# A change to a kernel

A Trainium2 kernel in Tile for eight cores. Each change is traced through the code before it is run; then its result is given, and at the end why.

## The inputs

The reference program's inputs, by name, type and shape, before any split over the cores:

~~~text
x: bfloat16 [3327, 256]
adj: bfloat16 [3327, 3327]
L0_gnn_W: bfloat16 [256, 256]
L0_gnn_b: bfloat16 [256]
L0_ffn_Wg: bfloat16 [8, 256]
L0_ffn_bg: bfloat16 [8]
L0_ffn_W1: bfloat16 [8, 1024, 256]
L0_ffn_b1: bfloat16 [8, 1024]
L0_ffn_W2: bfloat16 [8, 256, 1024]
L0_ffn_b2: bfloat16 [8, 256]
L1_gnn_W_proj: bfloat16 [256, 256]
L1_gnn_b_proj: bfloat16 [256]
L1_gnn_W_gcn: bfloat16 [256, 256]
L1_gnn_b_gcn: bfloat16 [256]
L1_ffn_router_w: bfloat16 [8, 256]
L1_ffn_w1: bfloat16 [8, 256, 256]
L1_ffn_b1: bfloat16 [8, 256]
L1_ffn_w2: bfloat16 [8, 256, 256]
L1_ffn_b2: bfloat16 [8, 256]
~~~

## The kernel

This version passes the check below.

~~~python
from contextlib import nullcontext
import concourse.bass as bass
import concourse.tile as tile
from concourse import mybir
_N_CORES = 8
BF = mybir.dt.bfloat16
F32 = mybir.dt.float32
F16 = mybir.dt.float16
U32 = mybir.dt.uint32
I32 = mybir.dt.int32
OP = mybir.AluOpType
AF = mybir.ActivationFunctionType
AX = mybir.AxisListType
N = 3327
D = 256
E = 8
HID = 1024
NT = 26
T = 416
CAP = 144
TOPK = 700
NS = E * CAP
NST = NS // 128
GROUP = [list(range(8))]
EPS = 1e-5
TW = (128, 128, 128, 32)
def input_shard_spec():
    core = ("core_a", "core_b", "hbm")
    return {
        "L0_ffn_W1": (core, None, None),
        "L0_ffn_W2": (core, None, None),
    }
def tiles_of(t):
    return t[:, 0:24, :].rearrange("p (r t) d -> p r t d", t=3)
def kernel(tc, ins, outs):
    from contextlib import ExitStack
    with ExitStack() as es:
        _kernel(tc, ins, outs, es)
def _kernel(tc, ins, outs, es):
    nc = tc.nc
    x, adj, out = ins["x"], ins["adj"], outs[0]
    V, S, G, PE, SP = nc.vector, nc.scalar, nc.gpsimd, nc.tensor, nc.sync
    pid = SP.partition_id()
    r_main = pid * 384
    r24 = pid * 16 + 3072
    r25 = pid * 16 + 3199
    from contextlib import ExitStack
    cst = es.enter_context(tc.sbuf_pool(name="cst", bufs=1))
    ps = es.enter_context(tc.psum_pool(name="ps", bufs=2))
    def sb(shape, dt, name, pool=None):
        return (pool or cst).tile(shape, dt, name=name)
    e0 = es.enter_context(ExitStack())
    p0 = e0.enter_context(tc.sbuf_pool(name="p0", bufs=1))
    anat = sb([128, 4, N], BF, "anat")
    w1n = sb([128, 8, D], BF, "w1n", p0)
    w2n = sb([128, 2, HID], BF, "w2n", p0)
    wt_own = sb([128, 4096], BF, "wt_own")
    xn = sb([128, NT, D], BF, "xn", p0)
    x_own = sb([128, 4, D], BF, "x_own")
    dummy = sb([128, 1], F32, "dummy")
    G.memset(dummy[:], 0.0)
    S.activation(dummy[:], dummy[:], AF.Gelu)
    V.memset(x_own[:, 3, :], 0.0)
    SP.dma_start(out=w1n[:], in_=ins["L0_ffn_W1"][0].rearrange("(t p) d -> p t d", p=128))
    SP.dma_start(out=x_own[:, 0:3, :], in_=x[bass.ds(r_main, 384), :].rearrange("(t p) d -> p t d", p=128))
    SP.dma_start(out=x_own[0:16, 3, :], in_=x[bass.ds(r24, 16), :])
    SP.dma_start(out=x_own[16:32, 3, :], in_=x[bass.ds(r25, 16), :])
    CH = [0, 7, 13, 20, 26]
    def load_adj(c):
        ca, cb = CH[c] * 128, (CH[c + 1] * 128 if c < 3 else N)
        return SP.dma_start(
            out=anat[:, 0:3, ca:cb], in_=adj[bass.ds(r_main, 384), ca:cb].rearrange("(t p) c -> p t c", p=128)
        )
    V.memset(anat[:, 3, :], 0.0)
    load_adj(0)
    SP.dma_start(out=anat[0:16, 3, :], in_=adj[bass.ds(r24, 16), :])
    SP.dma_start(out=anat[16:32, 3, :], in_=adj[bass.ds(r25, 16), :])
    load_adj(1)
    load_adj(2)
    sq = {}
    rows = {}
    small = sb([128, 128], BF, "small")
    sq["L0_gnn_W"] = sb([128, 2, D], BF, "w_l0")
    SP.dma_start(out=sq["L0_gnn_W"][:], in_=ins["L0_gnn_W"][:, :].rearrange("(k p) d -> p k d", p=128))
    rows["L0_gnn_b"] = sb([128, D], BF, "r_l0")
    G.memset(rows["L0_gnn_b"][:], 0.0)
    SP.dma_start(out=rows["L0_gnn_b"][0:1, :], in_=ins["L0_gnn_b"][:].rearrange("(o d) -> o d", o=1))
    SP.dma_start(out=small[0:64, :], in_=ins["L0_ffn_b1"][:, :].rearrange("e (t h) -> (e t) h", h=128))
    SP.dma_start(out=small[64:80, :], in_=ins["L0_ffn_b2"][:, :].rearrange("e (t h) -> (e t) h", h=128))
    SP.dma_start(out=small[80:96, :], in_=ins["L1_ffn_b1"][:, :].rearrange("e (t h) -> (e t) h", h=128))
    SP.dma_start(out=small[96:112, :], in_=ins["L0_ffn_Wg"][:, :].rearrange("e (t h) -> (e t) h", h=128))
    SP.dma_start(out=small[112:128, :], in_=ins["L1_ffn_router_w"][:, :].rearrange("e (t h) -> (e t) h", h=128))
    for n in ("L1_gnn_W_proj", "L1_gnn_W_gcn"):
        sq[n] = sb([128, 2, D], BF, "w_" + n)
        SP.dma_start(out=sq[n][:], in_=ins[n][:, :].rearrange("(k p) d -> p k d", p=128))
    for n, w in (("L0_ffn_bg", E), ("L1_gnn_b_proj", D), ("L1_gnn_b_gcn", D)):
        rows[n] = sb([128, w], BF, "r_" + n)
        G.memset(rows[n][:], 0.0)
        SP.dma_start(out=rows[n][0:1, :], in_=ins[n][:].rearrange("(o d) -> o d", o=1))
    b2l1 = sb([128, D], BF, "b2l1")
    G.memset(b2l1[:], 0.0)
    SP.dma_start(out=b2l1[0:8, :], in_=ins["L1_ffn_b2"][:, :])
    ident = sb([128, 128], BF, "ident")
    G.memset(ident[:], 0.0)
    G.affine_select(
        out=ident[:], in_=ident[:], compare_op=OP.not_equal, fill=1.0, base=0, pattern=[[-1, 128]], channel_multiplier=1
    )
    ones = sb([128, 128], BF, "ones")
    G.memset(ones[:], 1.0)
    ones32 = sb([128, 128], BF, "ones32")
    G.memset(ones32[:], 0.0)
    G.memset(ones32[0:32, :], 1.0)
    lstrict = sb([128, 128], BF, "lstrict")
    G.affine_select(
        out=lstrict[:], in_=ones[:], compare_op=OP.is_gt, fill=0.0, base=0, pattern=[[1, 128]], channel_multiplier=-1
    )
    iota_c = sb([128, CAP], BF, "iota_c")
    G.iota(iota_c[:], pattern=[[1, CAP]], base=-200, channel_multiplier=0, allow_small_or_imprecise_dtypes=True)
    iota8 = sb([128, 4, E], F32, "iota8")
    G.iota(iota8[:], pattern=[[0, 4], [1, E]], base=0, channel_multiplier=0, allow_small_or_imprecise_dtypes=True)
    sel = sb([128, E, 128], BF, "sel")
    G.memset(sel[:], 1.0)
    G.affine_select(
        out=sel[:], in_=sel[:], compare_op=OP.is_equal, fill=0.0, base=0,
        pattern=[[-1, E], [0, 128]], channel_multiplier=1,
    )
    def warm(n, rhs):
        wp = ps.tile([128, 512], F32, name="wp", tag="mm", bufs=4)
        w = rhs.shape[-1]
        for _ in range(n):
            PE.matmul(wp[:, 0:w], ident[:], rhs, start=True, stop=True)
    wsrc = sb([128, 256], BF, "wsrc", p0)
    V.memset(wsrc[:], 1.0)
    warm(20, wsrc[:])
    wt_all = sb([128, 8, 4096], BF, "wt_all")
    adjT = sb([128, NT, T], BF, "adjT", p0)
    filtT = sb([128, NT, T], BF, "filtT")
    m2w1 = sb([128, E, 2, D], BF, "m2w1")
    m2w2 = sb([128, E, 2, D], BF, "m2w2")
    x1 = sb([128, 4, D], F32, "x1")
    xk = sb([128, 4, D], BF, "xk")
    xb = sb([128, 4, D], BF, "xb")
    xkT = sb([128, 2, 512], BF, "xkT")
    smT = sb([128, 128], BF, "smT")
    smTf = sb([128, 96], F32, "smTf")
    G.memset(xb[:, 3, :], 0.0)
    sn = [0]
    def after(a, b):
        tc.add_manual_dep(
            a.ins, b.ins.name, mybir.DependencyInfo(mybir.DependencyClass.Sync, mybir.DependencyReason.DATA), reason="order"
        )
    def rsqrt(dst, var, n, fill=()):
        fill = list(fill)
        def other():
            if fill:
                fill.pop(0)()
        nw = sb([128, 3, 4], F32, f"nw{sn[0]}")
        sn[0] += 1
        v, y, t = nw[:, 0, 0:n], nw[:, 1, 0:n], nw[:, 2, 0:n]
        V.tensor_scalar(v, var, EPS, None, OP.add)
        other()
        V.tensor_scalar(y.bitcast(I32), v.bitcast(I32), -0.5, 1597463007.0, OP.mult, OP.add)
        other()
        for it in range(2):
            V.tensor_tensor(t, y, y, OP.mult)
            other()
            V.scalar_tensor_tensor(t, t, -0.5, v, OP.mult, OP.mult)
            other()
            V.scalar_tensor_tensor(dst if it == 1 else y, t, 1.5, y, OP.add, OP.mult)
            other()
        while fill:
            other()
    def moments():
        mv = sb([128, 4, 2], F32, f"mv{sn[0]}")
        rs = sb([128, 4], F32, f"rs{sn[0]}")
        nm = sb([128, 4], F32, f"nm{sn[0]}")
        st = sb([128, 4, 6], F32, f"st{sn[0]}")
        sn[0] += 1
        return mv, rs, nm, st
    def bn(m, src, tts):
        for tt in tts:
            V.bn_stats(m[3][:, tt, :], src[:, tt, :])
        for tt in tts:
            V.bn_aggr(m[0][:, tt, :], m[3][:, tt, :])
    def deviations(m, a, b, fill=()):
        rsqrt(m[1][:, a:b], m[0][:, a:b, 1], b - a, fill)
    def stats(src, a, b):
        m = moments()
        bn(m, src, range(a, b))
        deviations(m, a, b)
        return m
    def normalize(dst, src, m, tt):
        mv, rs, nm, _ = m
        if tt % 2 == 1:
            V.scalar_tensor_tensor(nm[:, tt : tt + 1], mv[:, tt, 0:1], -1.0, rs[:, tt : tt + 1], OP.mult, OP.mult)
        if tt % 2 == 0:
            return V.tensor_scalar(dst[:, tt, :], src[:, tt, :], mv[:, tt, 0:1], rs[:, tt : tt + 1], OP.subtract, OP.mult)
        else:
            return S.activation(dst[:, tt, :], src[:, tt, :], AF.Identity, scale=rs[:, tt : tt + 1], bias=nm[:, tt : tt + 1])
    def transposed(dst, src, tts, evac=None):
        for h in sorted({t // 2 for t in tts}):
            tt2 = [t for t in tts if t // 2 == h]
            n, c0 = len(tt2), tt2[0] * 128
            tp = ps.tile([128, 2, 256], BF, name="tp", tag="tp")
            for i, tt in enumerate(tt2):
                for k in range(2):
                    PE.transpose(tp[:, k, i * 128 : i * 128 + 128], src[:, tt, k * 128 : k * 128 + 128], ident[:])
            if evac is not None:
                evac(dst[:, :, c0 : c0 + n * 128], tp[:, :, 0 : n * 128])
            elif h == 0:
                V.tensor_copy(dst[:, :, c0 : c0 + n * 128], tp[:, :, 0 : n * 128])
            else:
                S.copy(dst[:, :, c0 : c0 + n * 128], tp[:, :, 0 : n * 128])
    def project(lhs, w, bias, tts, evac):
        for tt in tts:
            wd = TW[tt]
            pp = ps.tile([128, D], F32, name="pp", tag="mm", bufs=4)
            for k in range(2):
                PE.matmul(
                    pp[:], lhs[:, k, tt * 128 : tt * 128 + 128], w[:, k, :],
                    start=(k == 0), stop=(k == 1 and bias is None),
                )
            if bias is not None:
                PE.matmul(pp[:], ones[:], bias[:], start=False, stop=True)
            evac(tt, wd, pp[:wd, :])
    def agg_bank(name, tag, bufs):
        return [ps.tile([128, 512], F32, name=f"{name}{d}", tag=tag, bufs=bufs) for d in range(2)]
    def agg(acc, feat, mat, h, js, first=False, last=False):
        t0, t1 = (0, 256) if h == 0 else (256, T)
        js = list(js)
        for j in js:
            for d in range(2):
                ins_ = PE.matmul(
                    acc[d][:, 0 : t1 - t0], feat[:, j, d * 128 : d * 128 + 128], mat[:, j, t0:t1],
                    start=(first and j == js[0]), stop=(last and j == js[-1]),
                )
        return ins_.ins
    def agg_out(acc, dst, h):
        t0, t1 = (0, 256) if h == 0 else (256, T)
        V.tensor_copy(dst[:, 0, t0:t1], acc[0][:, 0 : t1 - t0])
        S.copy(dst[:, 1, t0:t1], acc[1][:, 0 : t1 - t0])
    zero_later = lambda: (V.memset(x1[:, 3, :], 0.0), V.memset(xkT[:, :, T:512], 0.0))
    m0 = stats(x_own, 0, 4)
    for tt in range(4):
        ready = normalize(xk, x_own, m0, tt)
    after(load_adj(3), ready)
    SP.dma_start(out=w2n[:], in_=ins["L0_ffn_W2"][0].rearrange("(k p) h -> p k h", p=128))
    with tc.collective(replica_groups=GROUP, shared_outs=[xn[:]], sems=1) as cc:
        (recv,) = cc.sems
        i0 = cc.remote_dma_broadcast_einops(
            tiles_of(xn), xk[:, 0:3, :], remote_sem=recv, repeat="R p t d -> S p R t d"
        )
        i1 = cc.remote_dma_broadcast_einops(
            xn[:, 24:26, :], xk[0:32, 3, :], remote_sem=recv, repeat="R (t p) d -> S (R p) t d", sizes={"t": 2}
        )
        cc.wait_inc(recv, i0 + i1, acquire=[xn[:]])
    for k in range(2):
        tp = ps.tile([128, 8, 128], BF, name="tp", tag="tp")
        for t in range(8):
            PE.transpose(tp[:, t, :], w1n[:, t, k * 128 : k * 128 + 128], ident[:])
        S.copy(wt_own[:, k * 1024 : k * 1024 + 1024].rearrange("p (t h) -> p t h", h=128), tp[:])
    def adj_pair(j, eng):
        tp = ps.tile([128, 2, T], BF, name="tpa", tag=("tp" if eng == 0 else "mm"), bufs=(2 if eng == 0 else 4))
        for i in range(2):
            c0 = (j + i) * 128 if j + i < 25 else 3199
            for tt in range(4):
                wd = TW[tt]
                PE.transpose(tp[:, i, tt * 128 : tt * 128 + wd], anat[:, tt, c0 : c0 + 128], ident[:, :wd])
        if j % 6 != 2:
            return S.copy(adjT[:, j : j + 2, :], tp[:]).ins
        else:
            V.tensor_copy(adjT[:, j : j + 2, :], tp[:])
    def relu_square(j):
        f, a_ = filtT[:, j : j + 2, :], adjT[:, j : j + 2, :]
        V.tensor_scalar(f, a_, 0.0, None, OP.max)
        V.tensor_tensor(f, f, a_, OP.mult)
    zero_later()
    def tanh_filter(j):
        S.activation(filtT[:, j : j + 2, :], filtT[:, j : j + 2, :], AF.Tanh)
    for q in range(0, 10):
        last = adj_pair(2 * q, q % 2)
        if q > 0:
            relu_square(2 * q - 2)
    relu_square(18)
    with tc.issue_after(last):
        for j in range(0, 16, 2):
            tanh_filter(j)
    accA = agg_bank("accA", "acc", 2)
    agg(accA, xn, adjT, 0, range(0, 20), first=True)
    for q in range(10, 13):
        adj_pair(2 * q, q % 2)
        relu_square(2 * q) if q < 12 else None
    V.memset(adjT[0:1, 25, :], 0.0)
    relu_square(24)
    for q in range(2):
        tp = ps.tile([128, 4, 2, 128], BF, name="tp", tag="tp")
        for t in range(4):
            for k in range(2):
                ht = 4 * q + t
                PE.transpose(tp[:, t, k, :], w2n[:, k, ht * 128 : ht * 128 + 128], ident[:])
        S.copy(
            wt_own[:, 2048 + q * 1024 : 3072 + q * 1024].rearrange("p (t h) -> p t h", h=256),
            tp[:].rearrange("p t k h -> p t (k h)"),
        )
    with tc.collective(replica_groups=GROUP, shared_outs=[wt_all[:]], sems=2) as cc:
        for q in range(2):
            dst = wt_all[:, :, q * 2048 : q * 2048 + 2048]
            inc = cc.remote_dma_broadcast_einops(
                dst, wt_own[:, q * 2048 : q * 2048 + 2048], remote_sem=cc.sems[q], repeat="R p f -> S p R f"
            )
            cc.wait_inc(cc.sems[q], inc, acquire=[dst])
    lastA = agg(accA, xn, adjT, 0, range(20, NT), last=True)
    tps = ps.tile([128, 128], BF, name="tps", tag="tp")
    PE.transpose(tps[:], small[:], ident[:])
    S.copy(smT[:], tps[:])
    S.copy(smTf[:], smT[:, 0:96])
    gsum = sb([128, 1, E], F32, "gsum")
    bgb = sb([128, 1, E], F32, "bgb")
    pm = ps.tile([128, 2, E], F32, name="pm", tag="mm", bufs=4)
    for k in range(2):
        PE.matmul(pm[:, 0, :], ones[:], smT[:, 96 + k : 112 : 2], start=(k == 0), stop=(k == 1))
    PE.matmul(pm[:, 1, :], ones[:], rows["L0_ffn_bg"][:], start=True, stop=True)
    S.copy(gsum[:, 0, :], pm[:, 0, :])
    S.copy(bgb[:, 0, :], pm[:, 1, :])
    aggT = xkT
    m1 = moments()
    def evac1(tt, wd, p):
        V.scalar_tensor_tensor(x1[:wd, tt, :], p, 0.0, x_own[:wd, tt, :], OP.max, OP.add)
        S.copy(xb[:wd, tt, :], x1[:wd, tt, :])
    agg_out(accA, aggT, 0)
    for j in (16, 18):
        tanh_filter(j)
    accB = agg_bank("accB", "mm", 4)
    with tc.issue_after(lastA):
        agg(accB, xn, adjT, 1, range(0, 10), first=True)
    project(aggT, sq["L0_gnn_W"], rows["L0_gnn_b"], (0, 1), evac1)
    bn(m1, x1, (0, 1))
    agg(accB, xn, adjT, 1, range(10, 18))
    pg = ps.tile([128, 4, E], F32, name="pg", tag="mm", bufs=4)
    def logits1(tts):
        transposed(xkT, xb, tts)
        for tt in tts:
            for k in range(2):
                PE.matmul(
                    pg[:, tt, :], xkT[:, k, tt * 128 : tt * 128 + 128], smT[:, 96 + k : 112 : 2], start=(k == 0), stop=(k == 1)
                )
    logits1((0, 1))
    agg(accB, xn, adjT, 1, range(18, NT), last=True)
    agg_out(accB, aggT, 1)
    project(aggT, sq["L0_gnn_W"], rows["L0_gnn_b"], (2, 3), evac1)
    bn(m1, x1, (2, 3))
    deviations(m1, 0, 4)
    logits1((2, 3))
    warm(9, xkT[:, 0, :])
    e0.close()
    p1 = es.enter_context(tc.sbuf_pool(name="p1", bufs=1))
    lg = sb([128, 4, E], F32, "lg", p1)
    mx = sb([128, 4, 8], F32, "mx", p1)
    ix = sb([128, 4, 8], U32, "ix", p1)
    ixf = sb([128, 4, 2], F32, "ixf", p1)
    o1 = sb([128, 4, E], F32, "o1", p1)
    o2 = sb([128, 4, E], F32, "o2", p1)
    mkb = sb([128, 4, E], BF, "mkb", p1)
    mkf = sb([128, 4, E], F32, "mkf", p1)
    dd = sb([128, 4, 1], F32, "dd", p1)
    c1 = sb([128, 4, 1], F32, "c1", p1)
    c2 = sb([128, 4, 1], F32, "c2", p1)
    cw = sb([128, 4, E], F32, "cw", p1)
    rk = sb([128, 4, E], F32, "rk", p1)
    def bc(t, a=0, b=4):
        return t.broadcast_to([128, b - a, E])
    def top2(a, b):
        for tt in range(a, b):
            V.max(mx[:, tt, :], lg[:, tt, :])
        for tt in range(a, b):
            V.max_index(ix[:, tt, :], mx[:, tt, :], lg[:, tt, :])
        V.tensor_copy(ixf[:, a:b, :], ix[:, a:b, 0:2])
        V.tensor_tensor(o1[:, a:b, :], iota8[:, a:b, :], bc(ixf[:, a:b, 0:1], a, b), OP.is_equal)
        V.tensor_tensor(o2[:, a:b, :], iota8[:, a:b, :], bc(ixf[:, a:b, 1:2], a, b), OP.is_equal)
    lb = sb([128, 4, E], F32, "lb", p1)
    V.tensor_tensor(lb[:], gsum[:].broadcast_to([128, 4, E]), bc(m1[0][:, :, 0:1]), OP.mult)
    V.tensor_tensor(lb[:], pg[:], lb[:], OP.subtract)
    V.tensor_tensor(lg[:], lb[:], bc(m1[1][:].unsqueeze(2)), OP.mult)
    V.tensor_tensor(lg[:], lg[:], bgb[:].broadcast_to([128, 4, E]), OP.add)
    top2(0, 4)
    V.tensor_tensor(mkb[:], o1[:], o2[:], OP.add)
    prk = ps.tile([128, 4, E], F32, name="prk", tag="mm", bufs=4)
    for tt in range(4):
        for u in range(tt):
            PE.matmul(prk[:, tt, :], ones[:], mkb[:, u, :], start=(u == 0), stop=False)
        PE.matmul(prk[:, tt, :], lstrict[:], mkb[:, tt, :], start=(tt == 0), stop=True)
    V.tensor_tensor(mkf[:], o1[:], o2[:], OP.add)
    V.scalar_tensor_tensor(rk[:], prk[:], -200.0, mkf[:], OP.add, OP.mult)
    for tt in range(4):
        ready = normalize(xk, x1, m1, tt)
    after(SP.dma_start(out=m2w1[:], in_=ins["L1_ffn_w1"][:, :, :].rearrange("e (k p) h -> p e k h", p=128)), ready)
    after(SP.dma_start(out=m2w2[:], in_=ins["L1_ffn_w2"][:, :, :].rearrange("e (k p) h -> p e k h", p=128)), ready)
    G.tensor_tensor(dd[:], mx[:, :, 0:1], mx[:, :, 1:2], OP.subtract)
    S.activation(c1[:], dd[:], AF.Tanh, scale=0.5)
    G.tensor_scalar(c2[:], c1[:], -0.5, 0.5, OP.mult, OP.add)
    G.tensor_scalar(c1[:], c1[:], 0.5, 0.5, OP.mult, OP.add)
    G.tensor_tensor(o1[:], o1[:], bc(c1[:]), OP.mult)
    G.tensor_tensor(o2[:], o2[:], bc(c2[:]), OP.mult)
    G.tensor_tensor(cw[:], o1[:], o2[:], OP.add)
    P = sb([128, 4, NS], BF, "P", p1)
    Pw = sb([128, 4, NS], BF, "Pw", p1)
    PT = sb([128, 4, 512], BF, "PT", p1)
    xg = sb([128, 2, NS], BF, "xg", p1)
    yT = sb([128, 2, NS], BF, "yT", p1)
    ys = wt_own[:, 0 : NST * D].rearrange("p (s d) -> p s d", d=D)
    junk = wt_own[:, NST * D : NST * D + N // 2 + 1]
    nz = sb([128, 8], F32, "nz")
    nzb = sb([128, E], BF, "nzb", p1)
    ovf = sb([128, 1], F32, "ovf")
    flag = sb([128, 1], I32, "flag")
    counts = sb([128, 2 * E], I32, "counts")
    def count_neighbours(q):
        a_ = anat[:, q // 2, :][:, (N // 2 + 1) * (q % 2) : min(N, (N // 2 + 1) * (q % 2 + 1))]
        V.tensor_scalar(junk[:, 0 : a_.shape[-1]], a_, 0.0, 0.0, OP.is_gt, OP.add, accum_out=nz[:, q : q + 1])
    def over_topk():
        V.tensor_tensor(nz[:, 0:4], nz[:, 0:8:2], nz[:, 1:8:2], OP.add)
        V.tensor_reduce(nz[:, 4:5], nz[:, 0:4], AX.X, OP.max)
        V.tensor_scalar(nzb[:], nz[:, 4:5].broadcast_to([128, E]), TOPK + 0.5, float(2 * CAP), OP.is_gt, OP.mult)
    def rare_flag():
        pf = ps.tile([128, 2, E], F32, name="pf", tag="mm", bufs=4)
        for u in range(4):
            PE.matmul(pf[:, 0, :], ones[:] if u < 3 else ones32[:], mkb[:, u, :], start=(u == 0), stop=(u == 3))
        PE.matmul(pf[:, 1, :], ones[:], nzb[:], start=True, stop=True)
        V.tensor_reduce(ovf[:], pf[:].rearrange("p a b -> p (a b)"), AX.X, OP.max)
        V.tensor_scalar(flag[:], ovf[:], CAP + 0.5, None, OP.is_gt)
        V.tensor_copy(counts[:], pf[:].rearrange("p a b -> p (a b)"))
    hp = es.enter_context(tc.sbuf_pool(name="hp", bufs=4))
    def select(e):
        es_ = slice(e * CAP, e * CAP + CAP)
        for tt in range(4):
            V.tensor_scalar(P[:, tt, es_], iota_c[:], rk[:, tt, e : e + 1], None, OP.is_equal)
    def weigh(e):
        es_ = slice(e * CAP, e * CAP + CAP)
        for tt in range(4):
            if e < 3:
                S.activation(Pw[:, tt, es_], P[:, tt, es_], AF.Copy, scale=cw[:, tt, e : e + 1])
            else:
                G.tensor_scalar(Pw[:, tt, es_], P[:, tt, es_], cw[:, tt, e : e + 1], None, OP.mult)
    def gather(e):
        es_ = slice(e * CAP, e * CAP + CAP)
        pq = ps.tile([128, 2, CAP], F32, name="pq", tag="mm", bufs=4)
        for d in range(2):
            for tt in range(4):
                PE.matmul(
                    pq[:, d, :], xk[:, tt, d * 128 : d * 128 + 128], P[:, tt, es_],
                    start=(tt == 0), stop=(tt == 3),
                )
        V.tensor_copy(xg[:, :, es_], pq[:])
    hTs = {}
    def ffn1(e, g):
        if g == 0:
            hTs[e] = hp.tile([128, 8, CAP], BF, name="hT")
        hT = hTs[e]
        W1T = wt_all[:, e, 0:2048].rearrange("p (k h) -> p k h", k=2)
        hts = range(3 * g, min(3 * g + 3, 8))
        ph = ps.tile([128, 3, CAP], F32, name="ph", tag="mm", bufs=4)
        for ht in hts:
            for k in range(2):
                PE.matmul(
                    ph[:, ht - 3 * g, :], W1T[:, k, ht * 128 : ht * 128 + 128], xg[:, k, e * CAP : e * CAP + CAP],
                    start=(k == 0), stop=(k == 1),
                )
        for ht in hts:
            b = smTf[:, e * 8 + ht : e * 8 + ht + 1]
            if g == 0:
                V.tensor_scalar(hT[:, ht, :], ph[:, ht - 3 * g, :], b, 0.0, OP.add, OP.max)
            else:
                S.activation(hT[:, ht, :], ph[:, ht - 3 * g, :], AF.Relu, bias=b)
    def ffn2(e):
        W2T = wt_all[:, e, 2048:4096].rearrange("p (t d) -> p t d", t=8)
        hT = hTs.pop(e)
        py = ps.tile([128, 2, CAP], F32, name="py", tag="mm", bufs=4)
        for d in range(2):
            for ht in range(8):
                PE.matmul(py[:, d, :], W2T[:, ht, d * 128 : d * 128 + 128], hT[:, ht, :], start=(ht == 0), stop=(ht == 7))
        for d in range(2):
            b = smTf[:, 64 + e * 2 + d : 64 + e * 2 + d + 1]
            if d == 0:
                V.tensor_scalar(yT[:, d, e * CAP : e * CAP + CAP], py[:, d, :], b, None, OP.add)
            else:
                S.activation(yT[:, d, e * CAP : e * CAP + CAP], py[:, d, :], AF.Identity, bias=b)
    sacc = []
    def slots(st):
        tp = ps.tile([128, 512], BF, name="tpp", tag="tp")
        for tt in range(4):
            PE.transpose(tp[:, tt * 128 : tt * 128 + 128], Pw[:, tt, st * 128 : st * 128 + 128], ident[:])
        V.tensor_copy(PT[:, st % 4, :], tp[:])
    def outputs(st):
        tp = ps.tile([128, D], BF, name="tpy", tag="tp")
        for d in range(2):
            PE.transpose(tp[:, d * 128 : d * 128 + 128], yT[:, d, st * 128 : st * 128 + 128], ident[:])
        S.copy(ys[:, st, :], tp[:])
    def scatter(st):
        if not sacc:
            sacc.extend(ps.tile([128, 2, D], F32, name=f"sa{h}", tag="acc") for h in range(2))
        last = st == NST - 1
        for tt in (0, 1, 2, 3) if st == 0 else (1, 0, 3, 2):
            PE.matmul(
                sacc[tt // 2][:, tt % 2, :], PT[:, st % 4, tt * 128 : tt * 128 + 128], ys[:, st, :],
                start=(st == 0 and tt % 2 == 0), stop=(last and tt % 2 == 0),
            )
    wpc = sb([128, 2, D], BF, "wpc", p1)
    bpb = sb([128, D], F32, "bpb", p1)
    def center_projection():
        pm = ps.tile([128, 2, D], F32, name="pm2", tag="mm", bufs=4)
        for k in range(2):
            PE.matmul(pm[:, 0, :], ones[:], sq["L1_gnn_W_proj"][:, k, :], start=(k == 0), stop=(k == 1))
        PE.matmul(pm[:, 1, :], ones[:], rows["L1_gnn_b_proj"][:], start=True, stop=True)
        for k in range(2):
            V.scalar_tensor_tensor(wpc[:, k, :], pm[:, 0, :], -1.0 / D, sq["L1_gnn_W_proj"][:, k, :], OP.mult, OP.add)
        V.tensor_copy(bpb[:], pm[:, 1, :])
    def rare_cases():
        wse = P[:].rearrange("p a b -> p (a b)")[:, 0:4096]
        sc = sb([128, 4, 2], F32, "sc", p1)
        sbias = sb([128, 10], F32, "sbias", p1)
        room = xg[:].rearrange("p a b -> p (a b)")
        Pe = room[:, 0:512].rearrange("p (t s) -> p t s", t=4)
        PTe = room[:, 512:1024]
        hTe = room[:, 1024:2048].rearrange("p (h t) -> p h t", h=8)
        yse = room[:, 2048:2304]
        wide = P[:].rearrange("p a b -> p (a b)")
        xge = wide[:, 4096:4352].rearrange("p (k s) -> p k s", k=2)
        yTe = wide[:, 4352:4608].rearrange("p (k s) -> p k s", k=2)
        Pwe = Pw[:, :, 0:128]
        V.scalar_tensor_tensor(rk[:], mkf[:], float(-CAP), rk[:], OP.mult, OP.add)
        with tc.For_i(0, -(-(T - CAP) // 128), 1) as r:
            with tc.For_i(0, E, 1) as e:
                count = nc.values_load(counts[0:1, bass.ds(e, 1)], min_val=0, max_val=T)
                with tc.If(count > r * 128 + CAP):
                    V.tensor_copy(wse, wt_all[:, bass.ds(e, 1), :].rearrange("p a b -> p (a b)"))
                    V.tensor_copy(sc[:, :, 0:1], rk[:, :, bass.ds(e, 1)])
                    V.tensor_copy(sc[:, :, 1:2], cw[:, :, bass.ds(e, 1)])
                    V.tensor_copy(sbias[:, 0:8], smTf[:, bass.ds(e * 8, 8)])
                    V.tensor_copy(sbias[:, 8:10], smTf[:, bass.ds(e * 2 + 64, 2)])
                    for tt in range(4):
                        V.tensor_scalar(Pe[:, tt, :], iota_c[:, 0:128], sc[:, tt, 0:1], None, OP.is_equal)
                        V.tensor_scalar(Pwe[:, tt, :], Pe[:, tt, :], sc[:, tt, 1:2], None, OP.mult)
                    pq = ps.tile([128, 2, 128], F32, name="pq", tag="mm", bufs=4)
                    for d in range(2):
                        for tt in range(4):
                            PE.matmul(
                                pq[:, d, :], xk[:, tt, d * 128 : d * 128 + 128], Pe[:, tt, :], start=(tt == 0), stop=(tt == 3)
                            )
                    V.tensor_copy(xge, pq[:])
                    W1T = wse[:, 0:2048].rearrange("p (k h) -> p k h", k=2)
                    W2T = wse[:, 2048:4096].rearrange("p (t d) -> p t d", t=8)
                    for ht in range(8):
                        ph = ps.tile([128, 128], F32, name="ph", tag="mm", bufs=4)
                        for k in range(2):
                            PE.matmul(ph[:], W1T[:, k, ht * 128 : ht * 128 + 128], xge[:, k, :], start=(k == 0), stop=(k == 1))
                        V.tensor_scalar(hTe[:, ht, :], ph[:], sbias[:, ht : ht + 1], 0.0, OP.add, OP.max)
                    for d in range(2):
                        py = ps.tile([128, 128], F32, name="py", tag="mm", bufs=4)
                        for ht in range(8):
                            PE.matmul(
                                py[:], W2T[:, ht, d * 128 : d * 128 + 128], hTe[:, ht, :], start=(ht == 0), stop=(ht == 7)
                            )
                        V.tensor_scalar(yTe[:, d, :], py[:], sbias[:, 8 + d : 9 + d], None, OP.add)
                    tp = ps.tile([128, 512], BF, name="tpp", tag="tp")
                    for tt in range(4):
                        PE.transpose(tp[:, tt * 128 : tt * 128 + 128], Pwe[:, tt, :], ident[:])
                    V.tensor_copy(PTe[:], tp[:])
                    tp = ps.tile([128, D], BF, name="tpy", tag="tp")
                    for d in range(2):
                        PE.transpose(tp[:, d * 128 : d * 128 + 128], yTe[:, d, :], ident[:])
                    V.tensor_copy(yse[:], tp[:])
                    for tt in range(4):
                        sx = ps.tile([128, D], F32, name="sx", tag="mm", bufs=4)
                        PE.matmul(sx[:], PTe[:, tt * 128 : tt * 128 + 128], yse[:], start=True, stop=True)
                        V.tensor_tensor(x1[: TW[tt], tt, :], sx[: TW[tt], :], x1[: TW[tt], tt, :], OP.add)
            V.scalar_tensor_tensor(rk[:], mkf[:], -128.0, rk[:], OP.mult, OP.add)
        crowded = nc.values_load(counts[0:1, E : E + 1], min_val=0, max_val=1 << 24)
        with tc.If(crowded > 0):
            largest_neighbours()
    def largest_neighbours():
        fv = wt_all[:, 0:2, :].rearrange("p a b -> p (a b)").bitcast(F32)[:, 0:N]
        wk = wt_all[:, 2:4, :].rearrange("p a b -> p (a b)").bitcast(F32)[:, 0:N]
        m8 = sb([128, 8], F32, "m8", p1)
        rounds = (TOPK + 7) // 8
        with tc.For_i(0, 4, 1) as tt:
            av = anat[:, bass.ds(tt, 1), :].rearrange("p a b -> p (a b)")
            V.tensor_scalar(fv, av, 0.0, None, OP.max)
            V.tensor_tensor(fv, fv, fv, OP.mult)
            S.activation(fv, fv, AF.Tanh)
            V.tensor_copy(wk, fv)
            with tc.For_i(0, rounds - 1, 1):
                V.max(m8[:], wk)
                V.match_replace(wk, m8[:], wk, -1.0)
            V.max(m8[:], wk)
            if TOPK % 8:
                V.memset(m8[:, TOPK % 8 : 8], -1.0)
            V.match_replace(wk, m8[:], wk, -1.0)
            V.scalar_tensor_tensor(av, wk, 0.0, fv, OP.is_lt, OP.mult)
        def refill(j, c0):
            tp = ps.tile([128, 4, 128], BF, name="tpk", tag="tp")
            for tt in range(4):
                PE.transpose(tp[:, tt, :], anat[:, tt, bass.ds(c0, 128)], ident[:])
            V.tensor_copy(filtT[:, bass.ds(j, 1), :].rearrange("p a b -> p (a b)"), tp[:].rearrange("p a b -> p (a b)")[:, 0:T])
        with tc.For_i(0, NT - 1, 1) as j:
            refill(j, j * 128)
        refill(NT - 1, 3199)
        V.memset(filtT[0:1, 25, :], 0.0)
    with tc.manual_schedule(engines={mybir.EngineType.PE, mybir.EngineType.Activation, mybir.EngineType.DVE}):
        select(0)
        gather(0)
        select(1)
        for g in range(3):
            ffn1(0, g)
        select(2)
        gather(1)
        for e in range(3):
            weigh(e)
        for i in range(E):
            slots(i)
            if i + 2 < E:
                gather(i + 2)
            if i + 1 < E:
                ffn1(i + 1, 0)
            if i == E - 1:
                rare_flag()
                slots(i + 1)
            if i > 0:
                outputs(i - 1)
            if i + 3 < E:
                select(i + 3)
                weigh(i + 3)
            if i + 1 < E:
                ffn1(i + 1, 1)
            if i > 0:
                scatter(i - 1)
            if i + 1 < E:
                ffn1(i + 1, 2)
            for q in range(8):
                if q % 6 + 1 == i:
                    count_neighbours(q)
            if i == 6:
                over_topk()
            if i == 4:
                center_projection()
            if 2 < i < 6:
                tanh_filter(14 + 2 * i)
            if i == E - 1:
                rare = nc.values_load(flag[0:1, 0:1], min_val=0, max_val=1)
            ffn2(i)
        with tc.If(rare > 0):
            rare_cases()
        for st in (NST - 2, NST - 1):
            outputs(st)
        for st in (NST - 2, NST - 1):
            scatter(st)
    def wt_view(e):
        v = wt_all[:, e : e + 2, :].rearrange("p a b -> p (a b)")
        return v[:, 0 : NT * D].rearrange("p (t d) -> p t d", d=D)
    spare = wt_all[:, 6:8, :].rearrange("p a b -> p (a b)")
    h2f = spare[:, 0:2048].bitcast(F32).rearrange("p (t d) -> p t d", d=D)
    h2o = spare[:, 2048:3072].rearrange("p (t d) -> p t d", d=D)
    oo = spare[:, 3072:4096].rearrange("p (t d) -> p t d", d=D)
    cbc = spare[:, 4096 : 4096 + E * T].rearrange("p (e t) -> p e t", t=T)
    h2a = wt_view(0)
    m2 = moments()
    def add_routed(tt):
        wd = TW[tt]
        V.tensor_tensor(x1[:wd, tt, :], sacc[tt // 2][:wd, tt % 2, :], x1[:wd, tt, :], OP.add)
        S.copy(xb[:wd, tt, :], x1[:wd, tt, :])
    def evac2(tt, wd, p):
        V.scalar_tensor_tensor(h2f[:wd, tt, :], p, m2[1][:wd, tt : tt + 1], bpb[:wd, :], OP.mult, OP.add)
        S.activation(h2o[:wd, tt, :], h2f[:wd, tt, :], AF.Tanh)
    ALL = {mybir.EngineType.PE, mybir.EngineType.Activation, mybir.EngineType.DVE}
    with tc.manual_schedule(engines=ALL):
        for tt in (0, 1):
            add_routed(tt)
        bn(m2, x1, (0, 1))
        transposed(xkT, xb, (0, 1), S.copy)
        deviations(
            m2, 0, 2, [
                lambda: add_routed(2), lambda: add_routed(3),
                lambda: bn(m2, x1, (2,)), lambda: bn(m2, x1, (3,)),
            ],
        )
        transposed(xkT, xb, (2, 3), S.copy)
        project(xkT, wpc, None, (0, 1), evac2)
        deviations(m2, 2, 4)
        project(xkT, wpc, None, (2, 3), evac2)
        warm(12, filtT[:, 0:2, :].rearrange("p a b -> p (a b)")[:, 0:512])
    def send_tokens(cc, dst, src, tt, sem):
        if tt < 3:
            d = tiles_of(dst)[:, :, tt, :]
            inc = cc.remote_dma_broadcast_einops(d, src[:, tt, :], remote_sem=sem, repeat="R p d -> S p R d")
        else:
            d = dst[:, 24:26, :]
            inc = cc.remote_dma_broadcast_einops(
                d, src[0:32, 3, :], remote_sem=sem, repeat="R (t p) d -> S (R p) t d", sizes={"t": 2}
            )
        return inc, d
    with tc.collective(replica_groups=GROUP, shared_outs=[h2a[:]], sems=4) as cc:
        for tt in range(4):
            inc, d = send_tokens(cc, h2a, h2o, tt, cc.sems[tt])
            cc.wait_inc(cc.sems[tt], inc, acquire=[d])
    aggT2 = sb([128, 2, 512], BF, "aggT2", p1)
    G.memset(aggT2[:, :, T:512], 0.0)
    order = [3 * r + tt for tt in range(3) for r in range(8)] + [24, 25]
    ex = sb([128, 4, E], F32, "ex", p1)
    cb = sb([128, 4, 128], BF, "cb", p1)
    G.memset(cb[:], 0.0)
    cT = sb([128, 512], BF, "cT", p1)
    oa = wt_view(2)
    def evac3(tt, wd, p):
        V.scalar_tensor_tensor(x1[:wd, tt, :], p, 0.0, x1[:wd, tt, :], OP.max, OP.add)
    def router(a, b):
        n = b - a
        pg = ps.tile([128, n, E], F32, name="pg2", tag="tp")
        for tt in range(a, b):
            for k in range(2):
                PE.matmul(
                    pg[:, tt - a, :], xkT[:, k, tt * 128 : tt * 128 + 128], smT[:, 112 + k : 128 : 2],
                    start=(k == 0), stop=(k == 1),
                )
        e_, q = ex[:, a:b, :], sb([128, 2, E], F32, f"q{a}", p1)
        u1, u2, mk = c1[:, a:b, :], c2[:, a:b, :], o1[:, a:b, :]
        def steps():
            yield V.tensor_copy(lg[:, a:b, :], pg[:])
            for tt in range(a, b):
                yield V.max(mx[:, tt, :], lg[:, tt, :])
            yield V.tensor_tensor(e_, lg[:, a:b, :], bc(mx[:, a:b, 0:1], a, b), OP.subtract)
            S.activation(e_, e_, AF.Tanh, scale=0.5)
            for tt in range(a, b):
                yield V.max_index(ix[:, tt, :], mx[:, tt, :], lg[:, tt, :])
            yield V.tensor_scalar(q[:], e_, -1.0, 1.0, OP.mult, OP.add)
            yield V.tensor_copy(ixf[:, a:b, :], ix[:, a:b, 0:2])
            yield V.reciprocal(q[:], q[:])
            yield V.tensor_tensor(mk, iota8[:, a:b, :], bc(ixf[:, a:b, 0:1], a, b), OP.is_equal)
            yield V.scalar_tensor_tensor(e_, e_, 1.0, q[:], OP.add, OP.mult)
            yield V.tensor_tensor(o2[:, a:b, :], iota8[:, a:b, :], bc(ixf[:, a:b, 1:2], a, b), OP.is_equal)
            yield V.tensor_reduce(u1, e_, AX.X, OP.add)
            yield V.tensor_tensor(mk, mk, o2[:, a:b, :], OP.add)
            yield V.tensor_tensor(e_, e_, mk, OP.mult)
            yield V.tensor_reduce(u2, e_, AX.X, OP.add)
            yield V.scalar_tensor_tensor(u2, u1, 1e-12, u2, OP.mult, OP.max)
            yield V.reciprocal(u2, u2)
            yield V.tensor_tensor(cb[:, a:b, 0:E], e_, bc(u2, a, b), OP.mult)
        it = steps()
        return [lambda: next(it, None)] * 19
    def weights2(a, b):
        t0, t1 = a * 128, min(b * 128, T)
        tpc = ps.tile([128, 256], BF, name="tpc", tag="tp")
        for tt in range(a, b):
            PE.transpose(tpc[:, (tt - a) * 128 : (tt - a) * 128 + 128], cb[:, tt, :], ident[:])
        V.tensor_copy(cT[:, a * 128 : b * 128], tpc[:])
        for e in range(0, E, 2):
            pb = ps.tile([128, 2, 256], F32, name="pb", tag="mm", bufs=4)
            for i in range(2):
                PE.matmul(pb[:, i, 0 : t1 - t0], sel[:, e + i, :], cT[:, t0:t1], start=True, stop=True)
            V.tensor_copy(cbc[:, e : e + 2, t0:t1], pb[:, :, 0 : t1 - t0])
    gs = {}
    G.memset(wt_all[:, 5, :].rearrange("p (q t) -> p q t", t=256)[:, :, T - 256 :], 0.0)
    def up(e, a, b):
        t0, t1 = a * 128, min(b * 128, T)
        w = t1 - t0
        g = wt_all[:, 4 + a // 2, e * 512 : e * 512 + 512].rearrange("p (h t) -> p h t", h=2)
        gs[e, a] = g
        pz = ps.tile([128, 2, 256], F32, name="pz", tag="mm", bufs=4)
        for h in range(2):
            for k in range(2):
                PE.matmul(
                    pz[:, h, 0:w], m2w1[:, e, k, h * 128 : h * 128 + 128], xkT[:, k, t0:t1], start=(k == 0), stop=(k == 1)
                )
        for h in range(2):
            S.activation(g[:, h, 0:w], pz[:, h, 0:w], AF.Gelu, bias=smTf[:, 80 + e * 2 + h : 80 + e * 2 + h + 1])
    def scale(e, a):
        t0, w = a * 128, 256 if a == 0 else 160
        g = gs[e, a]
        V.tensor_tensor(g[:, :, 0:w], g[:, :, 0:w], cbc[:, e : e + 1, t0 : t0 + w].broadcast_to([128, 2, w]), OP.mult)
    def down(tt):
        a, wd = tt // 2 * 2, TW[tt]
        acc = ps.tile([128, D], F32, name=f"ya{tt}", tag="acc")
        PE.matmul(acc[:], cT[:, tt * 128 : tt * 128 + 128], b2l1[:], start=True, stop=False)
        for e in range(E):
            g = gs[e, a]
            for k in range(2):
                PE.matmul(
                    acc[:], g[:, k, (tt - a) * 128 : (tt - a) * 128 + 128], m2w2[:, e, k, :],
                    start=False, stop=(e == E - 1 and k == 1),
                )
        V.tensor_tensor(oo[:wd, tt, :], acc[:wd, :], x1[:wd, tt, :], OP.add)
        inc, d = send_tokens(cc, oa, oo, tt, cc.sems[tt])
        cc.wait_inc(cc.sems[tt], inc, acquire=[d])
    def rest(a):
        G.tensor_tensor(x1[:, a : a + 2, :], x1[:, a : a + 2, :], xk[:, a : a + 2, :], OP.add)
    with tc.manual_schedule(engines=ALL), tc.collective(replica_groups=GROUP, shared_outs=[oa[:]], sems=4) as cc:
        accA = agg_bank("accA2", "acc", 2)
        agg(accA, h2a, filtT, 0, order, first=True, last=True)
        agg_out(accA, aggT2, 0)
        accB = agg_bank("accB2", "mm", 4)
        agg(accB, h2a, filtT, 1, order[0:8], first=True)
        project(aggT2, sq["L1_gnn_W_gcn"], rows["L1_gnn_b_gcn"], (0, 1), evac3)
        agg(accB, h2a, filtT, 1, order[8:], last=True)
        m3 = moments()
        bn(m3, x1, (0, 1))
        deviations(m3, 0, 2)
        normalize(xk, x1, m3, 1)
        normalize(xk, x1, m3, 0)
        agg_out(accB, aggT2, 1)
        transposed(xkT, xk, (0, 1))
        up(0, 0, 2)
        project(aggT2, sq["L1_gnn_W_gcn"], rows["L1_gnn_b_gcn"], (2, 3), evac3)
        up(1, 0, 2)
        up(2, 0, 2)
        rest(0)
        bn(m3, x1, (2, 3))
        r0 = router(0, 2)
        deviations(m3, 2, 4, r0[0:8])
        normalize(xk, x1, m3, 2)
        normalize(xk, x1, m3, 3)
        for f in r0[8:]:
            f()
        up(3, 0, 2)
        transposed(xkT, xk, (2, 3), V.tensor_copy)
        rest(2)
        for e in range(4, E):
            up(e, 0, 2)
        weights2(0, 2)
        r1 = router(2, 4)
        for e in range(E):
            scale(e, 0)
            for f in r1[2 * e : 2 * e + 2]:
                f()
        for f in r1[2 * E :]:
            f()
        for e in range(2):
            up(e, 2, 4)
        down(0)
        for e in range(2, 5):
            up(e, 2, 4)
        weights2(2, 4)
        for e in range(4):
            scale(e, 2)
        down(1)
        for e in range(5, E):
            up(e, 2, 4)
        for e in range(4, E):
            scale(e, 2)
        down(2)
        down(3)
    orow = out[0:3072, :].rearrange("(r t p) d -> p r t d", t=3, p=128)
    for tt in range(3):
        SP.dma_start(out=orow[:, :, tt, :], in_=tiles_of(oa)[:, :, tt, :])
    SP.dma_start(out=out[3072:3200, :], in_=oa[:, 24, :])
    SP.dma_start(out=out[3200:3327, :], in_=oa[1:128, 25, :])
~~~

## The check

Each version is built for the chip and then run in the instruction-level simulator with its race detector on. The run must end, and the outputs must be finite and agree with the reference within bounds. A version can fail by a data race, a semaphore race, a deadlock, NaN or inf, wrong values, a read of memory that it has not written, or a refusal by the build. The simulator fills memory that was never written with NaN and refuses most reads of bytes that still belong to an earlier tile. Tile gives a tile its slot at its first write; tiles of one tag take their slots in the order in which the code first writes them, while other ready work may be reordered; a deadlock over slots is found when the kernel is built.

## Change 1, to the kernel above

~~~diff
--- before.py
+++ after.py
@@ -149,27 +149,13 @@
         tc.add_manual_dep(
             a.ins, b.ins.name, mybir.DependencyInfo(mybir.DependencyClass.Sync, mybir.DependencyReason.DATA), reason="order"
         )
-    def rsqrt(dst, var, n, fill=()):
-        fill = list(fill)
-        def other():
-            if fill:
-                fill.pop(0)()
-        nw = sb([128, 3, 4], F32, f"nw{sn[0]}")
+    mhalf = sb([128, 4], F32, "mhalf")
+    V.memset(mhalf[:], -0.5)
+    def rsqrt(dst, var, n):
+        v = sb([128, 4], F32, f"v{sn[0]}")
         sn[0] += 1
-        v, y, t = nw[:, 0, 0:n], nw[:, 1, 0:n], nw[:, 2, 0:n]
-        V.tensor_scalar(v, var, EPS, None, OP.add)
-        other()
-        V.tensor_scalar(y.bitcast(I32), v.bitcast(I32), -0.5, 1597463007.0, OP.mult, OP.add)
-        other()
-        for it in range(2):
-            V.tensor_tensor(t, y, y, OP.mult)
-            other()
-            V.scalar_tensor_tensor(t, t, -0.5, v, OP.mult, OP.mult)
-            other()
-            V.scalar_tensor_tensor(dst if it == 1 else y, t, 1.5, y, OP.add, OP.mult)
-            other()
-        while fill:
-            other()
+        G.tensor_scalar(v[:, 0:n], var, EPS, None, OP.add)
+        G.tensor_tensor(dst, v[:, 0:n], mhalf[:, 0:n], OP.pow)
     def moments():
         mv = sb([128, 4, 2], F32, f"mv{sn[0]}")
         rs = sb([128, 4], F32, f"rs{sn[0]}")
@@ -182,8 +168,8 @@
             V.bn_stats(m[3][:, tt, :], src[:, tt, :])
         for tt in tts:
             V.bn_aggr(m[0][:, tt, :], m[3][:, tt, :])
-    def deviations(m, a, b, fill=()):
-        rsqrt(m[1][:, a:b], m[0][:, a:b, 1], b - a, fill)
+    def deviations(m, a, b):
+        rsqrt(m[1][:, a:b], m[0][:, a:b, 1], b - a)
     def stats(src, a, b):
         m = moments()
         bn(m, src, range(a, b))
@@ -660,7 +646,6 @@
     h2f = spare[:, 0:2048].bitcast(F32).rearrange("p (t d) -> p t d", d=D)
     h2o = spare[:, 2048:3072].rearrange("p (t d) -> p t d", d=D)
     oo = spare[:, 3072:4096].rearrange("p (t d) -> p t d", d=D)
-    cbc = spare[:, 4096 : 4096 + E * T].rearrange("p (e t) -> p e t", t=T)
     h2a = wt_view(0)
     m2 = moments()
     def add_routed(tt):
@@ -676,14 +661,12 @@
             add_routed(tt)
         bn(m2, x1, (0, 1))
         transposed(xkT, xb, (0, 1), S.copy)
-        deviations(
-            m2, 0, 2, [
-                lambda: add_routed(2), lambda: add_routed(3),
-                lambda: bn(m2, x1, (2,)), lambda: bn(m2, x1, (3,)),
-            ],
-        )
+        deviations(m2, 0, 2)
+        add_routed(2)
+        add_routed(3)
         transposed(xkT, xb, (2, 3), S.copy)
         project(xkT, wpc, None, (0, 1), evac2)
+        bn(m2, x1, (2, 3))
         deviations(m2, 2, 4)
         project(xkT, wpc, None, (2, 3), evac2)
         warm(12, filtT[:, 0:2, :].rearrange("p a b -> p (a b)")[:, 0:512])
@@ -751,11 +734,12 @@
         for tt in range(a, b):
             PE.transpose(tpc[:, (tt - a) * 128 : (tt - a) * 128 + 128], cb[:, tt, :], ident[:])
         V.tensor_copy(cT[:, a * 128 : b * 128], tpc[:])
-        for e in range(0, E, 2):
-            pb = ps.tile([128, 2, 256], F32, name="pb", tag="mm", bufs=4)
-            for i in range(2):
-                PE.matmul(pb[:, i, 0 : t1 - t0], sel[:, e + i, :], cT[:, t0:t1], start=True, stop=True)
-            V.tensor_copy(cbc[:, e : e + 2, t0:t1], pb[:, :, 0 : t1 - t0])
+    pbs = {}
+    def spread(a, q):
+        t0, t1 = a * 128, min(a * 128 + 256, T)
+        pb = pbs[a, q] = ps.tile([128, 4, 256], BF, name="pb", tag="tp")
+        for i in range(4):
+            PE.matmul(pb[:, i, 0 : t1 - t0], sel[:, 4 * q + i, :], cT[:, t0:t1], start=True, stop=True)
     gs = {}
     G.memset(wt_all[:, 5, :].rearrange("p (q t) -> p q t", t=256)[:, :, T - 256 :], 0.0)
     def up(e, a, b):
@@ -772,9 +756,11 @@
         for h in range(2):
             S.activation(g[:, h, 0:w], pz[:, h, 0:w], AF.Gelu, bias=smTf[:, 80 + e * 2 + h : 80 + e * 2 + h + 1])
     def scale(e, a):
-        t0, w = a * 128, 256 if a == 0 else 160
+        w = 256 if a == 0 else 160
         g = gs[e, a]
-        V.tensor_tensor(g[:, :, 0:w], g[:, :, 0:w], cbc[:, e : e + 1, t0 : t0 + w].broadcast_to([128, 2, w]), OP.mult)
+        V.tensor_tensor(
+            g[:, :, 0:w], g[:, :, 0:w], pbs[a, e // 4][:, e % 4 : e % 4 + 1, 0:w].broadcast_to([128, 2, w]), OP.mult
+        )
     def down(tt):
         a, wd = tt // 2 * 2, TW[tt]
         acc = ps.tile([128, D], F32, name=f"ya{tt}", tag="acc")
@@ -796,9 +782,9 @@
         agg(accA, h2a, filtT, 0, order, first=True, last=True)
         agg_out(accA, aggT2, 0)
         accB = agg_bank("accB2", "mm", 4)
-        agg(accB, h2a, filtT, 1, order[0:8], first=True)
+        agg(accB, h2a, filtT, 1, order[0:3], first=True)
         project(aggT2, sq["L1_gnn_W_gcn"], rows["L1_gnn_b_gcn"], (0, 1), evac3)
-        agg(accB, h2a, filtT, 1, order[8:], last=True)
+        agg(accB, h2a, filtT, 1, order[3:], last=True)
         m3 = moments()
         bn(m3, x1, (0, 1))
         deviations(m3, 0, 2)
@@ -806,42 +792,55 @@
         normalize(xk, x1, m3, 0)
         agg_out(accB, aggT2, 1)
         transposed(xkT, xk, (0, 1))
+        project(aggT2, sq["L1_gnn_W_gcn"], rows["L1_gnn_b_gcn"], (2, 3), evac3)
         up(0, 0, 2)
-        project(aggT2, sq["L1_gnn_W_gcn"], rows["L1_gnn_b_gcn"], (2, 3), evac3)
+        r0 = router(0, 2)
         up(1, 0, 2)
         up(2, 0, 2)
         rest(0)
         bn(m3, x1, (2, 3))
-        r0 = router(0, 2)
-        deviations(m3, 2, 4, r0[0:8])
+        deviations(m3, 2, 4)
+        for f in r0[:6]:
+            f()
         normalize(xk, x1, m3, 2)
         normalize(xk, x1, m3, 3)
-        for f in r0[8:]:
+        for f in r0[6:]:
             f()
         up(3, 0, 2)
+        up(4, 0, 2)
         transposed(xkT, xk, (2, 3), V.tensor_copy)
         rest(2)
+        r1 = router(2, 4)
+        up(5, 0, 2)
+        weights2(0, 2)
+        for e in range(2):
+            spread(0, e)
+        up(6, 0, 2)
+        for f in r1[:6]:
+            f()
+        for e in range(4):
+            scale(e, 0)
+            for f in r1[6 + 2 * e : 8 + 2 * e]:
+                f()
+        up(7, 0, 2)
+        for f in r1[14:]:
+            f()
         for e in range(4, E):
-            up(e, 0, 2)
-        weights2(0, 2)
-        r1 = router(2, 4)
-        for e in range(E):
             scale(e, 0)
-            for f in r1[2 * e : 2 * e + 2]:
-                f()
-        for f in r1[2 * E :]:
-            f()
         for e in range(2):
             up(e, 2, 4)
+        weights2(2, 4)
+        for e in range(2, 4):
+            up(e, 2, 4)
         down(0)
-        for e in range(2, 5):
+        for e in range(2):
+            spread(2, e)
+        for e in range(4, 7):
             up(e, 2, 4)
-        weights2(2, 4)
         for e in range(4):
             scale(e, 2)
         down(1)
-        for e in range(5, E):
-            up(e, 2, 4)
+        up(7, 2, 4)
         for e in range(4, E):
             scale(e, 2)
         down(2)
~~~

### Trace

1. Hunks in diff order.
- `rsqrt`: the Newton sequence on VectorE goes. New `mhalf` [128,4] F32 and `v{n}` [128,4] F32 in `cst`, and two GpSimd instructions, the second with `OP.pow`.
- `deviations`: loses `fill`.
- `cbc`, the view of `spare` from element 4096, is removed.
- m2 block: `add_routed(2)`, `add_routed(3)` and `bn(m2, x1, (2, 3))` become plain calls.
- `weights2` loses its broadcast; new `spread(a, q)` makes a BF PSUM tile [128,4,256], tag `tp`, written by `PE.matmul`.
- `scale` reads `pbs[a, e // 4]` in PSUM instead of `cbc` in SBUF.
- Last block: `agg` splits at 3 instead of 8; `project`, `router`, `up`, `weights2`, `spread`, `scale` and `down` are re-ordered; router slices change.

2. `rsqrt` operands. `G.tensor_scalar(v[:, 0:n], var, EPS, None, OP.add)` reads `m[0][:, a:b, 1]`, an SBUF tile written by `bn_aggr`. `mhalf` is filled by `V.memset(mhalf[:], -0.5)` before the first call. Does GpSimd touch PSUM? `v`, `mhalf`, `rs` and `mv` are all from `cst`, so no. The base is variance plus 1e-5, positive even for zero rows, so the power is finite (about 316 at most). The Trainium skill does not say which ALU operations GpSimd takes with two tensors, so the legality of `OP.pow` remains open.

3. Names and space. `sn[0]` advances in both `moments` and `rsqrt`: `mv0`, then `v1`, and so on, without repeats. Six [128,3,4] tiles become six [128,4] tiles plus `mhalf`; the sum shrinks.

4. m2 block. DVE order is now `add_routed(0)`, `(1)`, `bn` of 0 and 1, `add_routed(2)`, `(3)`, `evac2` of 0 and 1, `bn` of 2 and 3, `evac2` of 2 and 3. `evac2(0)` needs `m2[1][:, 0:2]`, produced by GpSimd from statistics already queued. Tiles 2 and 3 get their `bn` before `deviations(m2, 2, 4)`. Every producer comes first, and GpSimd waits for nothing later.

5. Removal of `cbc`. Elements 4096 to 7423 of `spare` lose their writer. Does any reader remain? The only one was `scale`, which now reads `pbs`. `h2f`, `h2o` and `oo` end at 4096, so nothing overlaps.

6. `agg` split. `order[0:3]` carries `first=True`: start at its first j. `order[3:]` carries `last=True`: 23 entries, stop at the last. Total 26 = NT. `accB2` takes two of four `mm` slots and `pp` has the other two. Closed.

7. Router slices. Yields: copy 1, max 2, subtract 1, max_index 2, then 13 single steps, 19 in all, matching `* 19`. `r0[:6]` and `r0[6:]` cover 19. For `r1`: `[:6]`, then e=0 gives 6:8, e=1 gives 8:10, e=3 gives 12:14, then `[14:]` gives five. All 19 run before `weights2(2, 4)` transposes `cb[:, 2:4]`; `r0` is complete before `weights2(0, 2)`. Closed.

8. `tp` slots (two). First writes in the block: transpose 0/1 (#1), router 0/2 (#2), transpose 2/3 (#3), router 2/4 (#4), tpc (#5), `spread(0,0)` (#6), `spread(0,1)` (#7), tpc (#8), `spread(2,0)` (#9), `spread(2,1)` (#10).
Can #6 or #7 hang? One needs #4 freed by `r1[0]`, which the code places after both spreads. That read is on DVE, behind the `cT` copy; the `cT` copy needs only tpc's transposes, earlier on PE, and `r1[0]` needs router matmuls earlier still. DVE reaches it while PE waits. No cycle.
#8 needs `scale(3, 0)` on the slot of #6. Scales 0 to 3 need gelus 0 to 3, long issued. The `cb` values also need `r1[18]`; its Tanh sits on ScalarE after `up(6)`, whose matmuls follow #7, already free. `r1[0]` to `r1[3]` precede that Tanh. No cycle.
#9 and #10 need `scale(7, 0)` and the second `cT` copy. `scale(7, 0)` needs `up(7, 0, 2)`, earlier on PE. Closed.

9. `scale` bytes. `pbs[a, e // 4][:, e % 4 : e % 4 + 1, 0:w]`: e=0 gives (a,0) row 0, e=5 gives (a,1) row 1, e=7 row 3. For a=2, `t1 - t0` is 416 − 256 = 160 and w is 160, so every read column is written. One tensor input is in PSUM and the other, `g`, in SBUF; VectorE is limited to one PSUM tensor input, so that is kept. bf16 reads of PSUM are legal by the PSUM page.

10. `spread` output. `ps.tile([128, 4, 256], BF, ...)` is 4·256·2 = 2048 bytes, one bank; row i starts at byte 512·i. Each write is a single group with `start=True, stop=True`, so bits cleared by the next start affect no partial sum.
Question: may the matmul write bf16? The instruction is `PE.matmul(pb[:, i, 0 : t1 - t0], sel[:, 4 * q + i, :], cT[:, t0:t1], start=True, stop=True)`, a normal matmul and not `PE.transpose`. The Trainium skill's page on PSUM gives TensorE fp32 output on trn2 with transposes alone as the exception, and bf16 matmul output only for another chip.
Do the other BF PSUM tiles contradict this? `tp`, `tps`, `tpp`, `tpy`, `tpc` and `tpk` are written only by `PE.transpose`; `pp`, `pz`, `pm`, `pq`, `ph`, `py`, `acc`, `sa` and the removed `pb` are F32. So `spread` is the only matmul with a narrow destination. This operand breaks the stated hardware rule, on every schedule.

11. Would the values matter if it were accepted? `sel` picks one bf16 row of `cT`, so each sum has one nonzero term and rounding to bf16 loses nothing. The former `cbc` was BF as well. The danger lies in legality alone.

12. Remaining order. `up(e, 2, 4)` writes `wt_all[:, 5]`, distinct from index 4 for a=0. `down(0)` and `down(1)` follow all a=0 scales; `down(2)` follows scales 4 to 7 for a=2. `cT[:, 0:256]` is written by `weights2(0, 2)` before `down(0)`. Nothing is left unwritten.

13. Weighing. Slots, router slices, PSUM coverage and lifetimes close. The open point on GpSimd `pow` is unsupported either way. The fault with ground under it is the bf16 destination of the normal matmul in `spread`, met when the instruction is built and so ahead of any run. Whether the builder enforces that rule is not shown in the printed lines, which leaves a real chance of acceptance. The forecast is a refusal by the build.

Verdict before the run: the build refuses it (chance of passing: 38 in 100).

### Result

The version was refused by the build.

~~~text
AssertionError: matmul output must be fp32 out.dtype=bfloat16
~~~

## Trying a fix

Step 10 found it: `out.dtype=bfloat16` is `pb` in `spread`. An F32 tile of 2048 bytes holds two experts, so `spread` needs four calls per half; later calls follow scales 0 to 3, and `r1[:6]` now precedes both first spreads, freeing `pg2` first.

~~~diff
--- before.py
+++ after.py
@@ -738,7 +738,7 @@
     def spread(a, q):
         t0, t1 = a * 128, min(a * 128 + 256, T)
-        pb = pbs[a, q] = ps.tile([128, 4, 256], BF, name="pb", tag="tp")
-        for i in range(4):
-            PE.matmul(pb[:, i, 0 : t1 - t0], sel[:, 4 * q + i, :], cT[:, t0:t1], start=True, stop=True)
+        pb = pbs[a, q] = ps.tile([128, 2, 256], F32, name="pb", tag="tp")
+        for i in range(2):
+            PE.matmul(pb[:, i, 0 : t1 - t0], sel[:, 2 * q + i, :], cT[:, t0:t1], start=True, stop=True)
     gs = {}
     G.memset(wt_all[:, 5, :].rearrange("p (q t) -> p q t", t=256)[:, :, T - 256 :], 0.0)
@@ -760,5 +760,5 @@
         g = gs[e, a]
         V.tensor_tensor(
-            g[:, :, 0:w], g[:, :, 0:w], pbs[a, e // 4][:, e % 4 : e % 4 + 1, 0:w].broadcast_to([128, 2, w]), OP.mult
+            g[:, :, 0:w], g[:, :, 0:w], pbs[a, e // 2][:, e % 2 : e % 2 + 1, 0:w].broadcast_to([128, 2, w]), OP.mult
         )
     def down(tt):
@@ -814,9 +814,9 @@
         up(5, 0, 2)
         weights2(0, 2)
+        for f in r1[:6]:
+            f()
         for e in range(2):
             spread(0, e)
         up(6, 0, 2)
-        for f in r1[:6]:
-            f()
         for e in range(4):
             scale(e, 0)
@@ -826,4 +826,6 @@
         for f in r1[14:]:
             f()
+        for e in range(2, 4):
+            spread(0, e)
         for e in range(4, E):
             scale(e, 0)
@@ -842,4 +844,6 @@
         down(1)
         up(7, 2, 4)
+        for e in range(2, 4):
+            spread(2, e)
         for e in range(4, E):
             scale(e, 2)
~~~

Every matmul destination becomes F32, and each `pb` still fills one bank, so PSUM stays at eight banks. The four added `tp` tiles reuse slots whose readers, scales 0 to 3 of the same half, stand earlier in the code, so no slot cycle arises. The product reads one PSUM input. The main remaining risk is `OP.pow` on GpSimd, which the first refusal may have hidden from a later build stage. Chance of passing: 77 in 100.

The patched version passed the check.

The run confirms that F32 `pb` tiles pass, in four calls per half with scales reading PSUM directly; the patched version was not run on a chip. It cures the fault and keeps the removal of `cbc`. It adds a wait: within each half, the two later spreads wait for scales 0 to 3 to free their slots. No run tested alone whether `r1[:6]` had to move. The printed code shows no other matmul to mend.

## Why change 1 failed

An ordinary matmul must write fp32 into PSUM on trn2; the builder asserts it, in line with the Trainium skill's page on PSUM. Before the change `pb` was an F32 tile of two experts, and `V.tensor_copy` narrowed the result on its way into `cbc` in SBUF. The change drops that copy and also declares `pb` itself BF, with four experts in one bank; in F32 four rows would take 4 × 256 × 4 = 4096 bytes, two banks. The dtype is the fault, not the missing copy: the patched version has no copy either.

The trace in hindsight. Step 10 decided it, by dtype and instruction, and step 13 placed it correctly at the build. The list of BF PSUM tiles in step 10 leaves out `tpa` in `adj_pair`; it too is written only by `PE.transpose`, so the conclusion stands.

The result settles step 13's doubt: the builder does enforce the rule. Step 2 left `OP.pow` on GpSimd open; the patched version keeps `rsqrt` as changed and passed, so the builder and simulator take it. The slot order of step 8 was not run: the failing version was never built, and the patched version issues `r1[:6]` before the spreads. Step 11's point about rounding to BF in PSUM was not run either, since `pb` is now F32.

To carry over. When a PSUM tile is given a dtype narrower than fp32, here to fit more into one bank, check which TensorE instruction writes it: on trn2 a transpose may write its input dtype, while an ordinary matmul must write fp32.
